# A change to a kernel

A Trainium2 kernel in raw Bass. Each change is traced through the code before it is run; then its result is given, and at the end why.

## The inputs

From the reference program:

~~~python
kernel_name = 'mk_recurrent_d1_jaxref_r8_3ca12a'
~~~

The reference program's inputs, by name, type and shape:

~~~text
L0_attn_x: float32 [8, 512, 128]
L0_attn_ln1_w: float32 [128]
L0_attn_ln1_b: float32 [128]
L0_attn_in_proj_w: float32 [644, 128]
L0_attn_conv_w: float32 [384, 4]
L0_attn_conv_b: float32 [384]
L0_attn_dt_bias: float32 [4]
L0_attn_A_log: float32 [4]
L0_attn_D: float32 [4]
L0_attn_norm_w: float32 [256]
L0_attn_out_proj_w: float32 [128, 256]
L0_attn_ln2_w: float32 [128]
L0_attn_ln2_b: float32 [128]
L0_attn_mlp_w1: float32 [512, 128]
L0_attn_mlp_b1: float32 [512]
L0_attn_mlp_w2: float32 [128, 512]
L0_attn_mlp_b2: float32 [128]
L0_ffn_n1_w: float32 [128]
L0_ffn_n2_w: float32 [128]
L0_ffn_wq: float32 [128, 128]
L0_ffn_wk: float32 [128, 128]
L0_ffn_wv: float32 [128, 128]
L0_ffn_wo: float32 [128, 128]
L0_ffn_qn_w: float32 [8]
L0_ffn_kn_w: float32 [8]
L0_ffn_gate_w: float32 [4, 128]
L0_ffn_e0_up: float32 [256, 128]
L0_ffn_e0_down: float32 [128, 256]
L0_ffn_e1_w1: float32 [256, 128]
L0_ffn_e1_w2: float32 [256, 128]
L0_ffn_e1_down: float32 [128, 256]
L0_ffn_e2_l1: float32 [256, 128]
L0_ffn_e2_l2: float32 [256, 256]
L0_ffn_e2_l3: float32 [256, 256]
L0_ffn_e2_l4: float32 [128, 256]
L0_ffn_e3_down: float32 [128, 128]
L0_ffn_e3_up: float32 [256, 128]
L0_ffn_e3_out: float32 [128, 256]
~~~

## The kernel

This version passes the check below. Parts that the changes do not touch are left out, as marked.

~~~python
from contextlib import ExitStack
import concourse.bass as bass
from concourse import mybir
F32 = mybir.dt.float32
F32R = mybir.dt.float32r
BF16 = mybir.dt.bfloat16
ALU = mybir.AluOpType
ACT = mybir.ActivationFunctionType
AX = mybir.AxisListType
P = 128
B, L, D = 8, 512, 128
T = L // P
NH, HP, NS = 4, 64, 64
DI = NH * HP
CONV = DI + 2 * NS
TAPS = 4
AH, HD = 16, 8
G = 4
# ... lines 19 to 21 left out
EPS = 1e-5
EPS_RMS = 1.1920929e-07
# ... lines 24 to 30 stand in the diff
                  ("gate", E), ("e0u", 256), ("e3a", 128), ("e2a", 256), ("w1", 512),
                  ("e3b", 256), ("e2b", 512), ("e2c", 512), ("e1a", 256), ("e1b", 256),
# ... lines 33 to 42 left out
def build(nc, x, weights, vectors, rows, consts, out):
    with ExitStack() as ctx:
# ... lines 45 to 48 left out
        per, lead, made = {}, {}, []
        def signal(name, per_round, ahead=0):
            sem = ctx.enter_context(nc.semaphore(name))
            per[sem.name], lead[sem.name] = per_round, ahead
            made.append(sem)
            return sem
        def at(sem, r, k):
            return (r + 2 + lead[sem.name]) * per[sem.name] + k
        W = sb("W", [P, W_TOTAL])
        vec = sb("vec", [P, V_TOTAL])
        row = sb("row", [P, R_TOTAL])
# ... lines 60 to 62 left out
        after = cst[:, 2 * P:3 * P]
        ones = cst[:, 3 * P:4 * P]
        future = cst[:, 4 * P:5 * P]
        before = cst[:, 5 * P:5 * P + 16].rearrange("p (e f) -> p e f", e=E)
        identb = sb("identb", [P, P], BF16)
        maskb = sb("maskb", [P, P], BF16)
# ... lines 69 to 92 left out
        qT = sb("qT", [P, G, L], F32R)
        kT = sb("kT", [P, G, L], F32R)
        va = sb("va", [P, T, AH, 32])
        mx = sb("mx", [P, T, G, 4])
        mhl = sb("mhl", [P, G, T, 4, 2])
        mT = sb("mT", [8, 2, L], F32R)
        pr = sb("pr", [P, 4, 2, L])
# ... lines 100 to 113 left out
        dec = sb("dec", [P, 3, T, NH])
        rs = sb("rs", [P, 2, NH, P])
        es = sb("es", [P, 2, NH, P])
        gm = sb("gm", [P, 2, P])
        wm = sb("wm", [P, 2, NH, P])
        xdt = sb("xdt", [P, 2, DI])
        xw = sb("xw", [P, 2, DI])
# ... lines 121 to 124 left out
        yz = sb("yz", [P, 2, DI])
        junk = sb("junk", [P, 2, DI])
        yss = sb("yss", [P, T])
# ... lines 128 to 144 left out
        share = pr[:].rearrange("p a h l -> p (a h) l")
        hm, h0, h2c = share[:, 0:4], share[:, 4:6], share[:, 6:8]
        h2a = rs[:].rearrange("p k h t -> p k (h t)")
        h2b = es[:].rearrange("p k h t -> p k (h t)")
        h1a = wm[:].rearrange("p k h t -> p k (h t)")
        h1 = sb("h1", [P, 2, L])
        h3a = sb("h3a", [P, L])
        h3b = sb("h3b", [P, 2, L])
# ... lines 153 to 158 stand in the diff
        wh_loaded = signal("wh_loaded", 0)
        wt_loaded = signal("wt_loaded", 0)
# ... lines 161 to 163 left out
        m_moved = [signal(f"m_moved{g}", 4 * 16) for g in range(G)]
# ... lines 165 to 168 left out
        pool_passed = signal("pool_passed", 0)
# ... lines 170 to 175 left out
        ot_ps = signal("ot_ps", G - 1)
# ... lines 177 to 183 left out
        qkT_ps = signal("qkT_ps", 2 * G)
        s_ps = signal("s_ps", G * UNITS)
# ... lines 186 to 191 stand in the diff
        y_ps = signal("y_ps", T)
        hn_ps = signal("hn_ps", T - 1)
# ... lines 194 to 200 left out
        ry_sb = signal("ry_sb", 2)
# ... lines 202 to 209 left out
        x2ss_sb = signal("x2ss_sb", 1)
# ... lines 211 to 219 left out
        dec_sb = signal("dec_sb", 1)
        seg_sb = signal("seg_sb", T)
        p_sb = signal("p_sb", G * UNITS)
        oT_sb = signal("oT_sb", G)
        yss_sb = signal("yss_sb", T)
# ... lines 225 to 230 left out
        ao_sb = signal("ao_sb", 2 * (G - 1))
# ... lines 232 to 246 left out
        mx_sb = signal("mx_sb", G * UNITS)
# ... lines 248 to 253 left out
        xdt_sb = signal("xdt_sb", T)
        gm_sb = signal("gm_sb", T)
        wm_sb = signal("wm_sb", T)
        yc_sb = signal("yc_sb", 2 * (T - 1))
        yz_sb = signal("yz_sb", T)
# ... lines 259 to 266 left out
        pm_sb = signal("pm_sb", G * UNITS)
        xw_sb = signal("xw_sb", T - 1)
        rn_sb = signal("rn_sb", 8, 1)
# ... lines 270 to 277 stand in the diff
                sp_e.sem_inc(sem, per[sem.name])
            sp_e.dma_start(xin[:], x[0].rearrange("(t p) c -> p t c", p=P)).then_inc(x_loaded, 16)
# ... lines 280 to 284 left out
            sp_e.sem_inc(xres_loaded, 16)
            sp_e.sem_inc(out_stored, 16)
# ... lines 287 to 321 left out
        def _(pe):
            def mm(o, lhsT, rhs, start=True, stop=True):
                return pe.matmul(o, lhsT, rhs, start=start, stop=stop, skip_group_check=True)
# ... lines 325 to 328 left out
            def prep_a(r):
                pe.wait_ge(xab_sb, at(xab_sb, r, 1))
                pe.wait_ge(seg_sb, at(seg_sb, r, T))
                transposes(R[1], lambda t: xa[:, t, :]).then_inc(xaT_ps, 1)
# ... lines 333 to 359 stand in the diff
                    pe.wait_ge(seg_sb, at(seg_sb, r, g))
                for t in range(T):
# ... lines 362 to 392 stand in the diff
                    if g == 0:
# ... lines 394 to 404 stand in the diff
                pe.wait_ge(yz_sb, at(yz_sb, r, g + 1))
                for t in range(T):
                    i = pe.transpose(R[3][:, t * P:(t + 1) * P], oT[:, g % 2, t * P:(t + 1) * P], ident)
                i.then_inc(ot_ps, 1)
            def cumulate(r):
                pe.wait_ge(dt_sb, at(dt_sb, r, 15))
                pe.wait_ge(mx_sb, at(mx_sb, r, 2 * UNITS - 1))
                flat = dta[:].rearrange("p c h -> p (c h)")
                for n, lhs in enumerate((upto, after, ones)):
                    i = mm(S[0][:, 0, 16 * n:16 * n + 16], lhs, flat)
                i.then_inc(cum_ps, 1)
            def segments(r, c):
                pe.wait_ge(rs_sb, at(rs_sb, r, c + 1))
                if c == 0:
                    pe.wait_ge(moe_sb, at(moe_sb, r, 4 * E))
                elif c == 1:
                    pe.wait_ge(h_sb, at(h_sb, r, 1))
                else:
                    pe.wait_ge(h_sb, at(h_sb, r, 2 * c - 1))
                mm(R[1][:, :], after, rs[:, c % 2].rearrange("p h t -> p (h t)")).then_inc(seg_ps, 1)
            def scan_inputs(r, c):
# ... lines 426 to 434 left out
                mm(R[2][:, 3 * P:4 * P], xact[0:NS, 2, s], cT[:, s]).then_inc(xt_ps, 1)
            def scan_outputs(r, c):
                s = slice(c * P, (c + 1) * P)
                pe.wait_ge(wm_sb, at(wm_sb, r, c + 1))
                pe.wait_ge(xdt_sb, at(xdt_sb, r, c + 1))
                if c == 0:
                    pe.wait_ge(moe_sb, at(moe_sb, r, 2 * E))
                else:
                    pe.wait_ge(h_sb, at(h_sb, r, 2 * c - 1))
                    pe.wait_ge(ao_sb, at(ao_sb, r, 2 * c))
# ... lines 445 to 451 left out
            def new_state(r, c):
                pe.wait_ge(xw_sb, at(xw_sb, r, c + 1))
                pe.wait_ge(gm_sb, at(gm_sb, r, c + 1))
                pe.wait_ge(seg_sb, at(seg_sb, r, c + 1))
                if c >= 1:
                    pe.wait_ge(mT_sb, at(mT_sb, r, c + 2))
                mm(R[1][0:NS, 0:DI], btok[:, c % 2, :], xw[:, c % 2, :]).then_inc(hn_ps, 1)
            def turn_y(r, c):
                pe.wait_ge(yz_sb, at(yz_sb, r, c + 1))
                pe.wait_ge(gm_sb, at(gm_sb, r, c + 1))
                for n in range(2):
                    i = pe.transpose(R[2][:, n * P:(n + 1) * P], yz[:, c % 2, n * P:(n + 1) * P], ident)
                i.then_inc(yT_ps, 1)
# ... lines 465 to 519 left out
            def stage_b(r, tail, head):
# ... lines 521 to 570 left out
                if head:
                    for n in range(2 * G):
# ... lines 573 to 576 left out
                        elif n % 2 == 0:
# ... lines 578 to 580 left out
                        transposes(bank(n % 4),
                                   lambda t: tokqk[:, t, n % 2, 4 * (n // 2):4 * (n // 2) + 4, :]
# ... lines 583 to 589 stand in the diff
                m_unit(0)
                if tail:
                    up(r, 4, "e2a", 1, x_in)
                m_unit(1)
                if tail:
                    up(r, 5, "w1", 0, [x1T[:]])
                m_unit(2)
                if tail:
                    up(r, 6, "w1", 1, [x1T[:]])
                m_unit(3)
# ... lines 600 to 604 left out
                m_unit(5)
                if tail:
                    up(r, 9, "e2b", 0, [h2a[:, 0], h2a[:, 1]], 5)
                m_unit(6)
                if tail:
                    up(r, 10, "e2b", 1, [h2a[:, 0], h2a[:, 1]])
                m_unit(7)
                if tail:
                    up(r, 11, "w1", 2, [x1T[:]])
                m_unit(8)
                if tail:
                    up(r, 12, "w1", 3, [x1T[:]])
# ... lines 617 to 645 stand in the diff
                    for t in range(T):
                        for n in range(4):
                            i = mm(R[0][:, t * P:(t + 1) * P], hm[:, n, t * P:(t + 1) * P],
                                   w("w2")[:, n * D:(n + 1) * D], n == 0, n == 3)
                    i.then_inc(mlp_ps, 1)
                if head:
                    ring_free(r, 21)
                    turn_maxima(r, 1, R[1])
                    cumulate(r)
# ... lines 655 to 702 stand in the diff
                pe.sem_inc(sem, per[sem.name])
# ... lines 704 to 719 left out
        def _(act):
# ... lines 721 to 729 left out
            def evac_maxima(r, g, o):
                act.wait_ge(mT_ps, at(mT_ps, r, g + 1))
                if g < 2:
                    act.wait_ge(m_moved[g + 2], at(m_moved[g + 2], r, 0))
                else:
                    act.wait_ge(m_moved[g - 2], at(m_moved[g - 2], r, 64))
                act.activation(mT[:, g % 2, :], o[0:8, :], ACT.Copy).then_inc(mT_sb, 1)
            def evac_values(r, g):
                act.wait_ge(pv_ps, at(pv_ps, r, UNITS * (g + 1)))
                if g == 1:
                    act.wait_ge(ot3_ps, at(ot3_ps, r, 1))
                else:
                    act.wait_ge(ot_ps, at(ot_ps, r, g - 1 if g else 0))
                act.activation(oT[:, g % 2, :], R[0][:, :], ACT.Copy).then_inc(oT_sb, 1)
            def evac_y(r, c):
                act.wait_ge(yT_ps, at(yT_ps, r, c + 1))
                act.wait_ge(op_ps, at(op_ps, r, 1))
                for n in range(2):
                    i = act.activation(yT[:, n, c * P:(c + 1) * P], R[2][:, n * P:(n + 1) * P], ACT.Copy,
                                       scale=vec[:, V_NORM + n:V_NORM + n + 1])
                i.then_inc(yT_sb, 1)
            def evac_a(r):
                act.wait_ge(xaT_ps, at(xaT_ps, r, 1))
                act.wait_ge(z_ps, at(z_ps, r, T))
                act.activation(xaT[:], R[1][:, :], ACT.Identity, bias=vec[:, V_LN1B:V_LN1B + 1],
                               scale=vec[:, V_LN1W:V_LN1W + 1]).then_inc(xaT_sb, 1)
# ... lines 756 to 775 left out
            def stage_b(r, tail, head):
# ... lines 777 to 791 left out
                if tail:
# ... lines 793 to 797 left out
                    for t in range(T):
                        i = act.activation(junk[:, t // 2, t % 2 * D:t % 2 * D + D], x2[:, t, :], ACT.Square,
                                           accum_out=x2ss[:, t:t + 1])
# ... lines 801 to 823 left out
                if head:
# ... lines 825 to 827 left out
                    act.activation(sp[:, 2], sp[:, 1], ACT.Exp, scale=-1.0).then_inc(spe_sb, 1)
                if tail:
                    act.wait_ge(gate_sb, at(gate_sb, r, 6))
                    act.wait_ge(wts_sb, at(wts_sb, r, 0))
                    act.activation(gt[:, 5], gt[:, 4], ACT.Exp).then_inc(gexp_sb, 1)
                if head:
                    act.wait_ge(e_ps, at(e_ps, r, 0))
                    for g in range(G):
                        act.wait_ge(qkT_ps, at(qkT_ps, r, 2 * g + 1))
                        act.activation(qT[:, g, :], bank(2 * g % 4), ACT.Copy).then_inc(qT_sb, 1)
                if tail:
                    act.wait_ge(moe_ps, at(moe_ps, r, 0))
                    act.wait_ge(pv_ps, at(pv_ps, r, 0))
                    act.wait_ge(seg_ps, at(seg_ps, r, 0))
                    act.wait_ge(wm_sb, at(wm_sb, r, 0))
# ... lines 843 to 869 left out
                if head:
                    act.wait_ge(z_sb, at(z_sb, r, T))
# ... lines 872 to 885 stand in the diff
                act.activation(gs[:], x2[:], ACT.Exp, scale=-1.0).then_inc(gs_sb, 1)
            def stage_a(r, tail):
# ... lines 888 to 890 left out
                act.wait_ge(yc_sb, at(yc_sb, r, 0))
# ... lines 892 to 922 stand in the diff
            for sem in act_sems:
                act.sem_inc(sem, per[sem.name])
            for sem in (ry_sb, r2_sb, r3_sb, aoT_sb, x2ss_sb, xfT_sb, x1T_sb, gexp_sb, act_up, gs_sb):
                act.sem_inc(sem, per[sem.name])
# ... lines 927 to 929 left out
            act.activation(neg_a[:], row[:, R_ALOG:R_ALOG + NH], ACT.Exp).then_inc(act_set, 1)
            evac_a(-2)
# ... lines 932 to 939 left out
            negative_exp(B - 1)
        @block.vector
        def _(dve):
# ... lines 943 to 945 left out
            def values(r, g, turned, done):
                view = R[3][:, :].rearrange("p (t j x) -> p t j x", t=T, j=4)
                dve.wait_ge(turned, at(turned, r, g + 1 if g < 3 else 1))
                dve.wait_ge(aoT_ps, at(aoT_ps, r, 1 if g < 3 else 0))
                dve.reciprocal(rden[:], view[:, :, :, HD]).then_inc(done, 1)
                dve.wait_ge(done, at(done, r, 2 * g + 1 if g < 3 else 1))
# ... lines 952 to 963 stand in the diff
                dve.tensor_copy(mhl[:, g, :, :, 0].bitcast(F32R), mx[:, :, g, :]).then_inc(mhl_sb, 1)
                dve.wait_ge(mhl_sb, at(mhl_sb, r, 2 * g + 1))
                tt(mhl[:, g, :, :, 1], mx[:, :, g, :], mhl[:, g, :, :, 0],
                   ALU.subtract).then_inc(mhl_sb, 1)
            def conv_taps(r, n, taps):
                for k in taps:
                    wk = vcol(V_CONVW + TAPS * n + k)
                    if k == TAPS - 1:
                        ts(cv[:, n], xc[:, n, k:k + L], wk, vcol(V_CONVB + n), ALU.mult,
# ... lines 973 to 977 left out
            def stats(r):
                dve.wait_ge(x_loaded, at(x_loaded, r, 16))
                for t in range(T):
                    i = dve.bn_stats(st6[:, t, :], xin[:, t, :])
                i.then_inc(stat_sb, 1)
                dve.wait_ge(stat_sb, at(stat_sb, r, 1))
                dve.sem_inc(dve_passed, 1)
                for t in range(T):
                    i = dve.bn_aggr(mv[:, t, :], st6[:, t, :])
                i.then_inc(stat_sb, 1)
            def norms(r):
                dve.wait_ge(rn_sb, at(rn_sb, r, 8))
                dve.wait_ge(xaT_ps, at(xaT_ps, r, 0))
                dve.wait_ge(xbT_ps, at(xbT_ps, r, 0))
                for t in range(T):
                    ts(xa[:, t, :], xin[:, t, :], mv[:, t, 0:1], lnv[:, 4, t:t + 1], ALU.subtract, ALU.mult)
                for t in range(T):
                    i = ts(xb[:, t, :], xin[:, t, :], mv[:, t, 0:1], lnv[:, 5, t:t + 1],
                           ALU.subtract, ALU.mult)
                i.then_inc(xab_sb, 1)
            def gate_logits(r):
                flat = [gt[:, n].rearrange("p t e -> p (t e)") for n in range(12)]
                dve.wait_ge(gate_ps, at(gate_ps, r, 1))
                dve.tensor_copy(flat[0], R[2][:, 0:T * E]).then_inc(gate_sb, 1)
                dve.wait_ge(gate_sb, at(gate_sb, r, 1))
                tt(flat[1], flat[0], flat[0], ALU.is_equal).then_inc(gate_sb, 1)
                ts(flat[2], flat[0], FMAX, -FMAX, ALU.min, ALU.max).then_inc(gate_sb, 1)
                dve.wait_ge(gate_sb, at(gate_sb, r, 3))
                tt(flat[3], flat[2], flat[1], ALU.mult).then_inc(gate_sb, 1)
# ... lines 1007 to 1071 left out
            def stage_b(r, tail, head):
# ... lines 1073 to 1111 left out
                if head:
# ... lines 1113 to 1118 left out
                    flat = sq[:].rearrange("p t a h d -> p t (a h d)")
                    tt(flat, flat, wqk[:].rearrange("p a h d -> p (a h d)").unsqueeze(1)
                       .broadcast_to([P, T, 2 * D]), ALU.mult).then_inc(nqk_sb, 1)
                    dve.wait_ge(nqk_sb, at(nqk_sb, r, 2))
                    dve.wait_ge(qkT_ps, at(qkT_ps, r, 0))
                    for a in range(2):
                        parts = tokqk[:, :, a, :, 0:2 * HD * (1 + a)]
                        dve.tensor_copy(
                            parts.rearrange("p t h (n d) -> p t h n d", d=HD)[:, :, :, ::1 + a].bitcast(F32R),
                            sq[:, :, a].unsqueeze(3).broadcast_to([P, T, AH, 2, HD])).then_inc(nqk_sb, 1)
# ... lines 1129 to 1132 left out
                if head:
                    dve.wait_ge(z_sb, at(z_sb, r, T))
                    tt(sp[:, 0], zraw[:, :, DI:DI + NH],
                       row[:, R_DTB:R_DTB + NH].unsqueeze(1).broadcast_to([P, T, NH]),
# ... lines 1137 to 1142 left out
                if head:
                    dve.wait_ge(e_ps, at(e_ps, r, 0))
                    for g in range(G):
                        dve.wait_ge(qkT_ps, at(qkT_ps, r, 2 * g + 2))
                        dve.tensor_copy(kT[:, g, :], bank((2 * g + 1) % 4)).then_inc(kT_sb, 1)
# ... lines 1148 to 1154 stand in the diff
                            conv_taps(r, 0, (1, 0))
                        if m == 2:
# ... lines 1157 to 1161 left out
                        if m == UNITS - 1:
                            split_maxima(r, 0)
                        if m == UNITS + 1 and tail:
# ... lines 1165 to 1179 left out
                for t in range(T):
                    if tail:
                        dve.wait_ge(moe_ps, at(moe_ps, r, t + 1))
                        for e in range(E):
# ... lines 1184 to 1186 left out
                                dve.wait_ge(wts_sb, at(wts_sb, r, 13))
                            stt(out=x2[:, t, MASKED:D], in0=R[(22 + t) % 4][:, e * OC:(e + 1) * OC],
# ... lines 1189 to 1195 stand in the diff
                    ts(gs[:], gs[:], 1.0, None, ALU.add).then_inc(gr_sb, 1)
                else:
                    dve.wait_ge(gr_sb, at(gr_sb, r, 1))
                    dve.reciprocal(gs[:, step - 1, :], gs[:, step - 1, :]).then_inc(gr_sb, 1)
            def scan_products(r, c):
                dve.wait_ge(xt_ps, at(xt_ps, r, c + 1))
                dve.wait_ge(y_ps, at(y_ps, r, c - 1))
                dve.wait_ge(xw_sb, at(xw_sb, r, c - 1 if c >= 2 else 0))
                dve.wait_ge(hn_ps, at(hn_ps, r, c - 1 if c >= 2 else 0))
                tt(xdt[:, c % 2, :].rearrange("p (h d) -> p h d", h=NH),
                   R[2][:, 0:DI].rearrange("p (h d) -> p h d", h=NH),
                   dt[:, c, :].unsqueeze(2).broadcast_to([P, NH, HP]), ALU.mult).then_inc(xdt_sb, 1)
                dve.tensor_copy(btok[:, c % 2, :], R[2][:, DI:DI + NS])
                tt(gm[:, c % 2, :], R[2][:, 3 * P:4 * P], upto, ALU.mult).then_inc(gm_sb, 1)
            def scan_weights(r, c):
                dve.wait_ge(seg_sb, at(seg_sb, r, c + 1))
                dve.wait_ge(gm_sb, at(gm_sb, r, c + 1))
                dve.wait_ge(y_ps, at(y_ps, r, c - 1))
                tt(wm[:, c % 2], es[:, c % 2], gm[:, c % 2, :].unsqueeze(1).broadcast_to([P, NH, P]),
                   ALU.mult).then_inc(wm_sb, 1)
            def scan_combine(r, c):
# ... lines 1217 to 1219 left out
                dve.wait_ge(yss_sb, at(yss_sb, r, c - 1))
# ... lines 1221 to 1231 left out
                tt(yz[:, c % 2, :], y, zraw[:, c, 0:DI], ALU.mult).then_inc(yz_sb, 1)
            def scan_state(r, c):
                dve.wait_ge(hn_ps, at(hn_ps, r, c + 1))
                if c == 0:
                    dve.tensor_copy(hst[:], R[1][0:NS, 0:DI]).then_inc(h_sb, 1)
                else:
                    tt(hdec[:].rearrange("p (h d) -> p h d", h=NH),
                       hst[:].rearrange("p (h d) -> p h d", h=NH),
                       dec[0:NS, 2, c, :].unsqueeze(2).broadcast_to([NS, NH, HP]),
# ... lines 1241 to 1243 left out
            def stage_a(r, tail):
                dve.wait_ge(rn_sb, at(rn_sb, r, 0))
                for t in range(T):
# ... lines 1247 to 1274 stand in the diff
                dve.sem_inc(sem, per[sem.name])
            stats(-2)
            dve.wait_ge(c_loaded, 48)
            dve.tensor_copy(identb[:], ident).then_inc(dve_set, 1)
            dve.tensor_copy(maskb[:], future).then_inc(dve_set, 1)
            for n, (col, scale) in enumerate(((R_QN, HD ** -0.5), (R_KN, 1.0))):
                ts(wqk[:, n], row[:, col:col + HD].unsqueeze(1).broadcast_to([P, AH, HD]), scale, None,
# ... lines 1282 to 1297 left out
        def _(pool):
            tt, ts = pool.tensor_tensor, pool.tensor_scalar
            def first_norms(r):
# ... lines 1301 to 1304 left out
                pool.sem_inc(pool_passed, 1)
# ... lines 1306 to 1313 left out
                pool.sem_inc(pool_passed, 1)
# ... lines 1315 to 1322 left out
            def stage_b(r, tail, head):
# ... lines 1324 to 1327 left out
                if head:
                    pool.wait_ge(xc_sb, at(xc_sb, r, 3))
                    pool.wait_ge(conv_sb, at(conv_sb, r, 0))
                    pool.sem_inc(pool_passed, 1)
# ... lines 1332 to 1334 left out
                    for i, k in enumerate((2, 1, 0)):
                        tap = V_CONVW + 4 * n + k
                        if i:
                            pool.wait_ge(conv_pool, at(conv_pool, r, 2 * i + 1))
                            pool.sem_inc(pool_passed, 1)
# ... lines 1340 to 1343 left out
            def decays(r, c, tail):
                pool.wait_ge(dt_sb, at(dt_sb, r, 15))
                if c == 0 and tail:
                    pool.wait_ge(up_ps, at(up_ps, r, 11))
                pool.wait_ge(seg_ps, at(seg_ps, r, c - 1))
                tt(rs[:, c % 2], upto.unsqueeze(1).broadcast_to([P, NH, P]),
                   dta[:, c, :].unsqueeze(2).broadcast_to([P, NH, P]), ALU.mult).then_inc(rs_sb, 1)
            def join(r):
                pool.wait_ge(gr_sb, at(gr_sb, r, 1 + T))
                tt(gs[:], x2[:], gs[:], ALU.mult).then_inc(og_sb, 1)
                pool.wait_ge(sv_sb, at(sv_sb, r, 1))
                pool.wait_ge(og_sb, at(og_sb, r, 1))
                tt(gs[:], x1[:], gs[:], ALU.mult).then_inc(og_sb, 1)
                pool.wait_ge(og_sb, at(og_sb, r, 2))
                pool.wait_ge(xres_loaded, at(xres_loaded, r, 16))
# ... lines 1359 to 1387 stand in the diff
                pool.sem_inc(sem, per[sem.name])
# ... lines 1389 to 1391 left out
            pool.memset(va[:], 0.0).then_inc(pool_set, 1)
# ... lines 1393 to 1395 left out
            pool.memset(va[:, :, :, HD:HD + 1], 1.0).then_inc(pool_set, 1)
# ... lines 1397 to 1406 left out
def kernel(**inputs):
# ... lines 1408 to 1415 left out
    blocks = {
# ... lines 1417 to 1438 left out
    def cols(v, n=1):
# ... lines 1440 to 1446 left out
    at = np.arange(P)
# ... lines 1448 to 1460 left out
~~~

## The check

Each version is built for the chip and then run in the instruction-level simulator with its race detector on. The run must end, and the outputs must be finite and agree with the reference within bounds. A version can fail by a data race, a semaphore race, a deadlock, NaN or inf, wrong values, a read of memory that it has not written, or a refusal by the build. The simulator fills memory that was never written with NaN and refuses most reads of bytes that still belong to an earlier tile. The race detector takes semaphore waits and drains, with what follows from them, as order. Queue order serves between TensorE's matmuls and transposes, except in the row-tile case below; on another engine it does not order a compute instruction's write after an earlier compute instruction's read, whatever the distance. It also counts as data races, when nothing orders them, two engines on one PSUM bank and 32-partition quadrant, reads included; two matmuls from different row tiles of one tiling mode into one bank and quadrant; and two Pool instructions in which different Q7 cores both read or both write the same 16 partitions, the cores being counted from each operand's start partition. A wait on an engine's compute instruction covers its earlier compute instructions. Most reads of SBUF or PSUM bytes last written under another tensor's name are refused, padding included.

## Change 1, to the kernel above

~~~diff
--- before.py
+++ after.py
@@ -24,7 +24,12 @@
 FMAX = 3.4028234663852886e38
 NEG = -1e30
 EXP_LN = "natural_log_exp_and_others"
-UNITS = 8
+UNIT = ((512, 512, (0, 1)), (512, 512, (2, 3)), (384, 512, (0, 1)), (384, 512, (2, 3)),
+        (256, 256, (0, 1, 2, 3)), (128, 256, (0, 1, 2, 3)))
+UNITS = len(UNIT)
+MAX_AT = {0: 12, 1: 13, 2: 14, 3: 15, 4: 16, 5: 17, 7: 18, 8: 19, 9: 20, 11: 21, 12: 22, 13: 23}
+LAST_MAX = max(MAX_AT)
+SIGMOID_AT = (5, 6, 8, 10, 12)
 W_COLS = {}
 _at = 0
 for _name, _n in (("qkv", 3 * D), ("x", CONV), ("zdt", DI + NH), ("wo", OC), ("op", 2 * D),
@@ -153,6 +158,8 @@
         gs = sb("gs", [P, T, D])
         S = [ps(f"S{i}", [P, 2, L]) for i in range(2)]
         R = [ps(f"R{i}", [P, L]) for i in range(4)]
+        S_flat = [p[:].rearrange("p b n -> p (b n)") for p in S]
+        pr_flat = [pr[:, i].rearrange("p b n -> p (b n)") for i in range(4)]
         def bank(i):
             return S[i // 2][:, i % 2, :]
         c_loaded = signal("c_loaded", 0)
@@ -186,6 +193,8 @@
         mT_ps = signal("mT_ps", G)
         e_ps = signal("e_ps", G * UNITS)
         pv_ps = signal("pv_ps", G * UNITS)
+        s_half_ps = signal("s_half_ps", 2 * G)
+        e_half_ps = signal("e_half_ps", 2 * G)
         cum_ps = signal("cum_ps", 1)
         seg_ps = signal("seg_ps", T)
         xt_ps = signal("xt_ps", T)
@@ -270,8 +279,11 @@
         og_sb = signal("og_sb", 3)
         pool_sems = made[:]
         block = ctx.enter_context(nc.Block())
-        def unit(u):
-            return u // 2, u % 2
+        def score_pair(e):
+            return e % 2 if e > LAST_MAX + 2 else 1
+        def blocks(flat, u, n=None):
+            cols, stride, heads = UNIT[u]
+            return flat.rearrange("p (h n) -> p h n", n=stride)[:, 0:len(heads), 0:n or cols]
         @block.sync
         def _(sp_e):
             for sem in (x_loaded, xres_loaded, c_moved, *m_moved, out_stored):
@@ -333,27 +345,33 @@
             def prep_b(r):
                 pe.wait_ge(xaT_sb, at(xaT_sb, r, 1))
                 transposes(R[1], lambda t: xb[:, t, :]).then_inc(xbT_ps, 1)
-            def max_scores(r, g, u):
-                i, pair = unit(u)
-                m = UNITS * g + u
-                which = u % 2 if g < 2 else 0
-                if m == 0 or m == 1:
+            def max_scores(r, m):
+                g, u = m // UNITS, m % UNITS
+                n, stride, heads = UNIT[u]
+                i = n // P - 1
+                pair = m % 2 if g < 2 else 0
+                if m < 2:
                     pe.wait_ge(qT_sb, at(qT_sb, r, G))
                     pe.wait_ge(kT_sb, at(kT_sb, r, G))
                 elif g < 2:
                     pe.wait_ge(mx_sb, at(mx_sb, r, m - 1))
+                elif m == 2 * UNITS:
+                    pe.wait_ge(dec_sb, at(dec_sb, r, 1))
                 else:
-                    pe.wait_ge(mx_sb, at(mx_sb, r, m - 1 if m == 2 * UNITS else m))
-                    if m == 2 * UNITS:
-                        pe.wait_ge(dec_sb, at(dec_sb, r, 1))
-                n = P * (i + 1)
-                for h in range(2):
-                    j = 32 * (2 * pair + h)
-                    mm(S[which][:, h, 0:n], qT[j:j + 32, g, i * P:(i + 1) * P], kT[j:j + 32, g, 0:n],
-                       True, False)
-                for h in range(2):
-                    o = mm(S[which][:, h, i * P:(i + 1) * P], identb[:], maskb[:], False, True)
-                o.then_inc(s_ps, 1)
+                    pe.wait_ge(mx_sb, at(mx_sb, r, m))
+                per_bank = L // stride
+                out = S[pair][:].rearrange("p b (h n) -> p b h n", n=stride)
+                for b in range(2):
+                    mm(out[:, b, :, i * P:(i + 1) * P], identb[:],
+                       maskb[:].unsqueeze(1).broadcast_to([P, per_bank, P]), True, False)
+                for h in range(per_bank):
+                    if h:
+                        pe.wait_ge(s_half_ps, at(s_half_ps, r, 2 * g + u - 3))
+                    for b in range(2):
+                        j = 32 * heads[b * per_bank + h]
+                        o = mm(out[:, b, h, 0:n], qT[j:j + 32, g, i * P:(i + 1) * P], kT[j:j + 32, g, 0:n],
+                               False, True)
+                    o.then_inc(s_half_ps if h < per_bank - 1 else s_ps, 1)
             def turn_maxima(r, g, o):
                 pe.wait_ge(mhl_sb, at(mhl_sb, r, 2 * g + 2))
                 if g >= 2:
@@ -362,31 +380,32 @@
                     i = pe.transpose(o[0:8, t * P:(t + 1) * P],
                                      mhl[:, g, t].rearrange("p j x -> p (j x)"), ident)
                 i.then_inc(mT_ps, 1)
-            def exp_scores(r, g, u):
-                i, pair = unit(u)
-                e = UNITS * g + u
-                which = 1 if g < 2 else u % 2
+            def exp_scores(r, e):
+                g, u = e // UNITS, e % UNITS
+                n, stride, heads = UNIT[u]
                 if e == 0:
                     pe.wait_ge(mx_sb, at(mx_sb, r, 2 * UNITS))
-                elif g < 2:
+                elif score_pair(e) == 1 == score_pair(e - 1):
                     pe.wait_ge(p_sb, at(p_sb, r, e))
-                elif e == 2 * UNITS:
+                elif score_pair(e - 2) == 1 and score_pair(e) == 0:
                     pe.wait_ge(mx_sb, at(mx_sb, r, 4 * UNITS))
-                elif e == 2 * UNITS + 1:
-                    pe.wait_ge(p_sb, at(p_sb, r, e - 1))
                 else:
                     pe.wait_ge(p_sb, at(p_sb, r, e - 1))
                 if u == 0:
                     pe.wait_ge(m_moved[g], at(m_moved[g], r, 64))
-                n = L - P * i
-                for h in range(2):
-                    j = 32 * (2 * pair + h)
-                    o = mm(S[which][:, h, 0:n], kT[j:j + 32, g, i * P:(i + 1) * P],
-                           qT[j:j + 32, g, i * P:L])
-                o.then_inc(e_ps, 1)
-            def weigh_values(r, g, u):
-                i, pair = unit(u)
-                e = UNITS * g + u
+                per_bank = L // stride
+                out = S[score_pair(e)][:].rearrange("p b (h n) -> p b h n", n=stride)
+                for h in range(per_bank):
+                    if h:
+                        pe.wait_ge(e_half_ps, at(e_half_ps, r, 2 * g + u - 3))
+                    for b in range(2):
+                        j = 32 * heads[b * per_bank + h]
+                        o = mm(out[:, b, h, 0:n], kT[j:j + 32, g, L - n:L - n + P], qT[j:j + 32, g, L - n:L])
+                    o.then_inc(e_half_ps if h < per_bank - 1 else e_ps, 1)
+            def weigh_values(r, e):
+                g, u = e // UNITS, e % UNITS
+                n, stride, heads = UNIT[u]
+                i = T - n // P
                 pe.wait_ge(pm_sb, at(pm_sb, r, e + 1))
                 pe.wait_ge(p_sb, at(p_sb, r, e + 1))
                 if u == 0:
@@ -394,11 +413,10 @@
                         pe.wait_ge(moe_sb, at(moe_sb, r, 3 * E))
                     else:
                         pe.wait_ge(oT_sb, at(oT_sb, r, g))
-                n = L - P * i
-                for h in range(2):
-                    j = 2 * pair + h
-                    o = mm(R[0][32 * j:32 * j + 32, i * P:L], va[:, i, 4 * g + j, :],
-                           pr[:, e % 4, h, 0:n], i == 0, i == T - 1)
+                p = blocks(pr_flat[e % 4], u)
+                for h, j in enumerate(heads):
+                    o = mm(R[0][32 * j:32 * j + 32, i * P:L], va[:, i, 4 * g + j, :], p[:, h, :],
+                           i == 0, i == T - 1)
                 o.then_inc(pv_ps, 1)
             def turn_values(r, g):
                 pe.wait_ge(oT_sb, at(oT_sb, r, g + 1))
@@ -583,7 +601,7 @@
                                    .rearrange("p j x -> p (j x)")).then_inc(qkT_ps, 1)
                 def m_unit(m):
                     if head:
-                        max_scores(r, m // UNITS, m % UNITS)
+                        max_scores(r, m)
                 x_in = [xfT[:]]
                 if tail:
                     up(r, 3, "e2a", 0, x_in)
@@ -617,29 +635,25 @@
                 m_unit(9)
                 if tail:
                     up(r, 13, "e2c", 0, [h2b[:, 0], h2b[:, 1]], 11)
-                m_unit(10)
                 if tail:
                     up(r, 14, "e2c", 1, [h2b[:, 0], h2b[:, 1]])
-                m_unit(11)
                 if head:
                     ring_free(r, 15)
                     turn_maxima(r, 0, R[3])
                 if tail:
                     up(r, 16, "e1a", 0, x_in)
-                m_unit(12)
+                m_unit(10)
                 if tail:
                     up(r, 17, "e1a", 1, x_in)
-                m_unit(13)
+                m_unit(11)
                 if tail:
                     up(r, 18, "e1b", 0, x_in)
-                m_unit(14)
                 if tail:
                     if head:
                         ring_free(r, 19)
                     else:
                         pe.wait_ge(act_up, at(act_up, r, 12))
                     mm(R[19 % 4][:, :], w("e1b")[:, P:2 * P], xfT[:]).then_inc(up_ps, 1)
-                m_unit(15)
                 if tail:
                     ring_free(r, 20)
                     pe.wait_ge(act_up, at(act_up, r, 13))
@@ -655,48 +669,45 @@
                 if tail:
                     experts_down(r, 0, head)
                 if head:
-                    exp_scores(r, 0, 0)
-                    max_scores(r, 2, 0)
+                    exp_scores(r, 0)
+                    max_scores(r, MAX_AT[0])
                 if tail:
                     experts_down(r, 1, head)
                 if head:
-                    exp_scores(r, 0, 1)
-                    max_scores(r, 2, 1)
+                    exp_scores(r, 1)
+                    max_scores(r, MAX_AT[1])
                 if tail:
                     experts_down(r, 2, head)
                     experts_down(r, 3, head)
             def stage_a(r):
-                for g in range(G):
-                    for u in range(UNITS):
-                        e = UNITS * g + u
-                        if e == 0:
-                            scan_inputs(r, 0)
-                            segments(r, 0)
-                        if e > 1:
-                            exp_scores(r, g, u)
-                            if g < 2:
-                                max_scores(r, g + 2, u)
-                        if e > 0:
-                            weigh_values(r, (e - 1) // UNITS, (e - 1) % UNITS)
-                        if u == 0 and g > 0:
-                            segments(r, g)
-                            scan_inputs(r, g)
-                        if u == 2:
-                            if g in (1, 2):
-                                turn_maxima(r, g + 1, R[1])
-                            if g >= 1:
-                                turn_values(r, g - 1)
-                        if u == 3:
-                            scan_outputs(r, g)
-                        if u == 4 and g < T - 1:
-                            new_state(r, g)
-                        if u == 7:
-                            turn_y(r, g)
-                        if g == 3 and u == 4:
-                            prep_a(r)
-                        if g == 3 and u == 6:
-                            prep_b(r)
-                weigh_values(r, G - 1, UNITS - 1)
+                scan_inputs(r, 0)
+                segments(r, 0)
+                for e in range(G * UNITS):
+                    g, u = e // UNITS, e % UNITS
+                    if e > 1:
+                        exp_scores(r, e)
+                        if e in MAX_AT:
+                            max_scores(r, MAX_AT[e])
+                    if e > 0:
+                        weigh_values(r, e - 1)
+                    if u == 0 and g > 0:
+                        segments(r, g)
+                        scan_inputs(r, g)
+                    if u == 2 and g >= 1:
+                        turn_values(r, g - 1)
+                    if (g, u) in ((1, 2), (2, 3)):
+                        turn_maxima(r, g + 1, R[1])
+                    if u == 3:
+                        scan_outputs(r, g)
+                    if u == 4 and g < T - 1:
+                        new_state(r, g)
+                    if u == UNITS - 1:
+                        turn_y(r, g)
+                    if (g, u) == (3, 3):
+                        prep_a(r)
+                    if (g, u) == (3, 5):
+                        prep_b(r)
+                weigh_values(r, G * UNITS - 1)
             for sem in pe_sems:
                 pe.sem_inc(sem, per[sem.name])
             for sem in (op_ps, ot3_ps, aoT_ps, wo_ps, xfT_ps, x1T_ps, gate_ps, up_ps, mlp_ps, moe_ps):
@@ -872,14 +883,11 @@
                     act.wait_ge(spa_sb, at(spa_sb, r, 1))
                     act.activation(zs, zs, ACT.Silu).then_inc(zs_sb, 1)
                     evac_maxima(r, 1, R[1])
-            def exponentiate(r, g, u):
-                i, _ = unit(u)
-                e = UNITS * g + u
-                which = 1 if g < 2 else u % 2
+            def exponentiate(r, e):
                 act.wait_ge(e_ps, at(e_ps, r, e + 1))
                 act.wait_ge(pv_ps, at(pv_ps, r, e - 3))
-                n = L - P * i
-                act.activation(pr[:, e % 4, :, 0:n], S[which][:, :, 0:n], ACT.Exp).then_inc(p_sb, 1)
+                act.activation(blocks(pr_flat[e % 4], e % UNITS), blocks(S_flat[score_pair(e)], e % UNITS),
+                               ACT.Exp).then_inc(p_sb, 1)
             def negative_exp(r):
                 act.wait_ge(moe_sb, at(moe_sb, r, T * E))
                 act.wait_ge(og_sb, at(og_sb, r, 0))
@@ -892,31 +900,31 @@
                 act.wait_ge(xw_sb, at(xw_sb, r, 0))
                 act.activation(dec[:].rearrange("p a c h -> p (a c h)"), S[0][:, 0, 0:48],
                                ACT.Exp).then_inc(dec_sb, 1)
-                for g in range(G):
-                    for u in range(UNITS):
-                        exponentiate(r, g, u)
-                        if u == 0:
-                            if g > 0:
-                                evac_values(r, g - 1)
-                                evac_y(r, g - 1)
-                        if u == (1 if g == 0 else 0):
-                            act.wait_ge(seg_ps, at(seg_ps, r, g + 1))
-                            act.wait_ge(wm_sb, at(wm_sb, r, g - 1))
-                            act.activation(es[:, g % 2].rearrange("p h t -> p (h t)"), R[1][:, :],
-                                           ACT.Exp).then_inc(seg_sb, 1)
-                        if u == 2 and g in (1, 2):
-                            evac_maxima(r, g + 1, R[1])
-                        if u == 5:
-                            act.wait_ge(yz_sb, at(yz_sb, r, g + 1))
-                            act.wait_ge(ry_sb, at(ry_sb, r, 1))
-                            act.wait_ge(yss_sb, at(yss_sb, r, g - 1))
-                            act.wait_ge(x2ss_sb, at(x2ss_sb, r, 1))
-                            act.activation(junk[:, g % 2, :], yz[:, g % 2, :], ACT.Square,
-                                           accum_out=yss[:, g:g + 1]).then_inc(yss_sb, 1)
-                        if u == 3 and g == 0 and tail:
-                            negative_exp(r)
-                        if u == 5 and g == 3:
-                            evac_a(r)
+                for e in range(G * UNITS):
+                    g, u = e // UNITS, e % UNITS
+                    exponentiate(r, e)
+                    if u == 0:
+                        if g > 0:
+                            evac_values(r, g - 1)
+                            evac_y(r, g - 1)
+                    if u == (1 if g == 0 else 0):
+                        act.wait_ge(seg_ps, at(seg_ps, r, g + 1))
+                        act.wait_ge(wm_sb, at(wm_sb, r, g - 1))
+                        act.activation(es[:, g % 2].rearrange("p h t -> p (h t)"), R[1][:, :],
+                                       ACT.Exp).then_inc(seg_sb, 1)
+                    if (g, u) in ((1, 2), (2, 3)):
+                        evac_maxima(r, g + 1, R[1])
+                    if u == 5:
+                        act.wait_ge(yz_sb, at(yz_sb, r, g + 1))
+                        act.wait_ge(ry_sb, at(ry_sb, r, 1))
+                        act.wait_ge(yss_sb, at(yss_sb, r, g - 1))
+                        act.wait_ge(x2ss_sb, at(x2ss_sb, r, 1))
+                        act.activation(junk[:, g % 2, :], yz[:, g % 2, :], ACT.Square,
+                                       accum_out=yss[:, g:g + 1]).then_inc(yss_sb, 1)
+                    if e == 3 and tail:
+                        negative_exp(r)
+                    if (g, u) == (3, 4):
+                        evac_a(r)
                 evac_y(r, T - 1)
                 evac_b(r)
                 evac_values(r, G - 1)
@@ -952,12 +960,13 @@
                 tt(ao[:, :, 32 * g:32 * g + 32].rearrange("p t (j d) -> p t j d", j=4),
                    view[:, :, :, 0:HD], rden[:].unsqueeze(3).broadcast_to([P, T, 4, HD]),
                    ALU.mult).then_inc(done, 1)
-            def maxima(r, g, u):
-                i, pair = unit(u)
-                which = u % 2 if g < 2 else 0
-                dve.wait_ge(s_ps, at(s_ps, r, UNITS * g + u + 1))
-                dve.tensor_reduce(mx[:, i, g, 2 * pair:2 * pair + 2], S[which][:, :, 0:P * (i + 1)],
-                                  AX.X, ALU.max, negate=True).then_inc(mx_sb, 1)
+            def maxima(r, m):
+                g, u = m // UNITS, m % UNITS
+                n, _, heads = UNIT[u]
+                dve.wait_ge(s_ps, at(s_ps, r, m + 1))
+                dve.tensor_reduce(mx[:, n // P - 1, g, heads[0]:heads[-1] + 1],
+                                  blocks(S_flat[m % 2 if g < 2 else 0], u), AX.X, ALU.max,
+                                  negate=True).then_inc(mx_sb, 1)
             def split_maxima(r, g):
                 dve.wait_ge(mx_sb, at(mx_sb, r, UNITS * (g + 1)))
                 dve.wait_ge(mT_ps, at(mT_ps, r, g + 1 - G))
@@ -1148,7 +1157,7 @@
                     dve.wait_ge(xc_sb, at(xc_sb, r, 3))
                     dve.wait_ge(conv_sb, at(conv_sb, r, 0))
                     for m in range(2 * UNITS):
-                        maxima(r, m // UNITS, m % UNITS)
+                        maxima(r, m)
                         if m == 0:
                             conv_taps(r, 0, (3, 2))
                         if m == 1:
@@ -1189,7 +1198,7 @@
                                 scalar=wts[:, t, e:e + 1], in1=x2[:, t, MASKED:D],
                                 op0=ALU.mult, op1=ALU.add).then_inc(moe_sb, 1)
                     if head and t < 2:
-                        maxima(r, 2, t)
+                        maxima(r, MAX_AT[t])
             def sigmoid(r, step):
                 if step == 0:
                     dve.wait_ge(gs_sb, at(gs_sb, r, 1))
@@ -1247,28 +1256,28 @@
                     i = ts(xn[:, t, :], xin[:, t, :], mv[:, t, 0:1], lnv[:, 1, t:t + 1],
                            ALU.subtract, ALU.mult)
                 i.then_inc(xn_sb, 1)
-                for g in range(G):
-                    for u in range(UNITS):
-                        if 0 < g < 2 or g == 0 and u >= 2:
-                            maxima(r, g + 2, u)
-                        if u == (1 if g == 0 else 0):
-                            scan_products(r, g)
-                        if u == (2 if g == 0 else 1):
-                            scan_weights(r, g)
-                        if tail and (g, u) in ((0, 6), (0, 7), (1, 1), (1, 4), (1, 7)):
-                            sigmoid(r, ((0, 6), (0, 7), (1, 1), (1, 4), (1, 7)).index((g, u)))
-                        if u == 2 and g >= 1:
-                            values(r, g - 1, ot_ps, ao_sb)
-                        if u == 4:
-                            scan_combine(r, g)
-                        if u == 5 and g < T - 1:
-                            scan_state(r, g)
-                        if u == 6 and g == 1:
-                            stats(r)
-                        if u == 5 and g == 2:
-                            norms(r)
-                    if g < 2:
-                        split_maxima(r, g + 2)
+                for e in range(G * UNITS):
+                    g, u = e // UNITS, e % UNITS
+                    if e in MAX_AT and e > 1:
+                        maxima(r, MAX_AT[e])
+                        if MAX_AT[e] % UNITS == UNITS - 1:
+                            split_maxima(r, MAX_AT[e] // UNITS)
+                    if u == (1 if g == 0 else 0):
+                        scan_products(r, g)
+                    if u == (2 if g == 0 else 1):
+                        scan_weights(r, g)
+                    if u == 2 and g >= 1:
+                        values(r, g - 1, ot_ps, ao_sb)
+                    if u == 4:
+                        scan_combine(r, g)
+                    if u == 5 and g < T - 1:
+                        scan_state(r, g)
+                    if e in SIGMOID_AT and tail:
+                        sigmoid(r, SIGMOID_AT.index(e))
+                    if (g, u) == (1, 5):
+                        stats(r)
+                    if (g, u) == (2, 4):
+                        norms(r)
             for sem in dve_sems:
                 dve.sem_inc(sem, per[sem.name])
             for sem in (ao3_sb, x1_sb, ln2_sb, x2_sb, xf_sb, x1n_sb, gate_sb, wts_sb, h1_sb, sv_sb, moe_sb, gr_sb):
@@ -1359,29 +1368,28 @@
                 tt(xres[:], gs[:], xres[:], ALU.add).then_inc(og_sb, 1)
             def stage_a(r, tail):
                 decays(r, 0, tail)
-                for g in range(G):
-                    for u in range(UNITS):
-                        e = UNITS * g + u
-                        pool.wait_ge(p_sb, at(p_sb, r, e + 1))
-                        pool.sem_inc(pool_passed, 1)
-                        keep = pr[:, e % 4, :, 0:P]
-                        pool.affine_select(out=keep, in_=keep, compare_op=ALU.is_ge, fill=0.0, base=0,
-                                           pattern=[[0, 2], [1, P]], channel_multiplier=-1)\
-                            .then_inc(pm_sb, 1)
-                        if u == 1 and g < T - 1:
-                            pool.wait_ge(xdt_sb, at(xdt_sb, r, g + 1))
-                            pool.wait_ge(dec_sb, at(dec_sb, r, 1))
-                            pool.wait_ge(hn_ps, at(hn_ps, r, g - 1 if g >= 2 else 0))
-                            tt(xw[:, g % 2, :].rearrange("p (h d) -> p h d", h=NH),
-                               xdt[:, g % 2, :].rearrange("p (h d) -> p h d", h=NH),
-                               dec[:, 1, g, :].unsqueeze(2).broadcast_to([P, NH, HP]),
-                               ALU.mult).then_inc(xw_sb, 1)
-                        if u == 4 and g < T - 1:
-                            decays(r, g + 1, tail)
-                        if u == 0 and g == 2 and tail:
-                            join(r)
-                        if u == 1 and g == 2:
-                            first_norms(r)
+                for e in range(G * UNITS):
+                    g, u = e // UNITS, e % UNITS
+                    pool.wait_ge(p_sb, at(p_sb, r, e + 1))
+                    pool.sem_inc(pool_passed, 1)
+                    keep = blocks(pr_flat[e % 4], u, P)
+                    pool.affine_select(out=keep, in_=keep, compare_op=ALU.is_ge, fill=0.0, base=0,
+                                       pattern=[[0, len(UNIT[u][2])], [1, P]], channel_multiplier=-1)\
+                        .then_inc(pm_sb, 1)
+                    if u == 1 and g < T - 1:
+                        pool.wait_ge(xdt_sb, at(xdt_sb, r, g + 1))
+                        pool.wait_ge(dec_sb, at(dec_sb, r, 1))
+                        pool.wait_ge(hn_ps, at(hn_ps, r, g - 1 if g >= 2 else 0))
+                        tt(xw[:, g % 2, :].rearrange("p (h d) -> p h d", h=NH),
+                           xdt[:, g % 2, :].rearrange("p (h d) -> p h d", h=NH),
+                           dec[:, 1, g, :].unsqueeze(2).broadcast_to([P, NH, HP]),
+                           ALU.mult).then_inc(xw_sb, 1)
+                    if u == 3 and g < T - 1:
+                        decays(r, g + 1, tail)
+                    if u == 0 and g == 2 and tail:
+                        join(r)
+                    if u == 1 and g == 2:
+                        first_norms(r)
             for sem in pool_sems:
                 pool.sem_inc(sem, per[sem.name])
             for sem in (x1b_sb, og_sb):
~~~

### Trace

1. Hunks in order.
- Constants: UNITS 8 to 6; units 4 and 5 hold four heads at stride 256; MAX_AT, LAST_MAX = 13, SIGMOID_AT.
- `S_flat`, `pr_flat`: flat views, same tensors.
- New semaphores `s_half_ps`, `e_half_ps`, 8 per round.
- `score_pair`, `blocks`.
- `max_scores`: mask matmul first, start True; scores accumulate with start False; S[0], S[1].
- `exp_scores`: new wait branches, two heads per bank.
- `weigh_values`: up to four heads into R[0].
- PE stage_b: m_unit 12 to 15 removed, 10 and 11 moved.
- PE stage_a: flat loop, turn_maxima, prep_a, prep_b moved; R[1], R[3].
- ACT: `exponentiate`, evac_maxima, evac_a moved.
- DVE: `maxima`, split_maxima, sigmoid, stats, norms moved.
- Pool: `keep` with four heads, `decays` at u == 3.

2. Counts. s_ps: m_unit 0 to 11 (m_unit(4) stands in omitted lines) plus MAX_AT values 12 to 23 gives 24 = G*UNITS. Half semaphores: units 4 and 5, one increment each, four groups, 8. The wait `2 * g + u - 3` gives 1 for (0,4), 2 for (0,5), 8 for (3,5), each the increment just issued. Both are created among the PE signals; the line forming `pe_sems` is left out.

3. Do row tiles collide in `max_scores`? Unit 4: out is [p, 2, 2, 256]; `heads[b * per_bank + h]` sends rows 0 and 64 to banks 0 and 1 at h = 0, rows 32 and 96 at h = 1. The h = 1 pair waits on s_half_ps, carried by the last h = 0 matmul, and matmuls complete in order. Same-mode row tiles in one bank are therefore separated by a wait. `exp_scores` has the same shape with e_half_ps. The K = 128 mask matmul is another tiling mode than the K = 32 scores.

4. Written bits. The mask matmul with start True clears the bank's bits on all four quadrants and sets them on columns i*P to (i+1)*P of each head block (the Trainium skill, "PSUM — Partial Sum Buffer"). Unit 4, i = 1: bits at 128:256 and 384:512. The h = 0 score over 0:256 overwrites 0:128 and adds onto the mask at 128:256; h = 1 does likewise at 256:512. Unit 5, i = 0: mask at 0:128 and 256:384, scores add there. Unit 0, i = 3: mask at 384:512. In `exp_scores`, h = 1 with start True clears bits but keeps h = 0's data, and nothing accumulates afterwards. The mask output is 2 x 128 columns in one bank, rhs [P, 2, 128] with a zero step; the Trainium skill does not say whether that step is refused.

5. Coverage. Maxima: i = 3 (units 0, 1), 2 (units 2, 3), 1, 0; `mx[:, n // P - 1, g, heads[0]:heads[-1] + 1]` fills all. `weigh_values`: i = T - n//P = 0, 0, 1, 1, 2, 3; units 0 and 1 start each head's quadrant, later ones add on columns i*P:L. Key block `L - n` equals i*P. `blocks` reads only 0:n per head, bytes written by that unit; `keep` takes each head's diagonal 128 columns.

6. S ownership. `score_pair(e)` is 1 for e up to 15, then e % 2. e = 1 to 15: waits p_sb e, the previous Exp out of S[1]. e = 16: score_pair(14) = 1, own 0, waits mx_sb 24, last reduce from S[0]. e = 17: score_pair(16) = 0, else branch, p_sb 16 = Exp 15 on S[1]. e = 18: score_pair(16) = 0, else, p_sb 17 = Exp 16 on S[0]. e = 23: p_sb 22 = Exp 21. e = 0 waits mx_sb 12. For m = 12 only dec_sb remains: `cumulate` waited mx_sb 11 (m = 10, last on S[0]) and ACT's dec follows cum_ps. m of 13 and up waits mx_sb m. S is ordered throughout.

7. m_moved and deadlock. Group 2's maxima end at m = 17, e = 5; split follows; turn_maxima(2) at e = 8; exp at e = 12 needs m_moved[2]. Group 3 ends at e = 13; turn_maxima(3) at e = 15; exp 18 needs m_moved[3]. The SP issue lines are left out. In stage_b, turn_maxima(0) needs maxima(5), issued long before. DVE sigmoid at e = 5, 6, 8, 10, 12 precedes Pool `join` at e = 12; DVE e = 12 needs xt_ps(2) and seg, from PE e = 12, whose `segments(2)` needs `decays(2)` at Pool e = 9, before join. PE weigh_values(12) at e = 13 needs pm_sb 13, issued before join; weigh_values(13) at e = 14 follows join, which needs only DVE e = 12. No cycle appears.

8. R[1] order in group 2: segments(2) at e = 12, turn_maxima(3) at 15, new_state(2) at 16. turn_maxima(g = 3) waits `seg_sb at g` = 3, the es Exp of chunk 2. new_state(2) waits `mT_sb, c + 2` = 4, evac_maxima(3), issued by ACT at e = 15 after Exp 15, whose e_ps precedes it. segments(3) waits h_sb 5, in scan_state(2). Group 1: turn at e = 8 waits seg_sb 2; new_state(1) waits mT_sb 3. Does turn_maxima(2) overwrite new_state(0)'s result early? segments(1) waited h_sb 1 before it.

9. R[1] in group 3: segments(3) e = 18; prep_a at e = 21 waits seg_sb 4 and xab_sb (norms at DVE e = 16, needing rn_sb from first_norms at Pool e = 13, after stats at e = 11). evac_a at ACT e = 22; prep_b at e = 23 waits xaT_sb 1. Order xn, stats, norms is kept on DVE. Does stats at e = 11 block on x_loaded cyclically? The reload presumably follows xn_sb, but those lines are left out.

10. Swapped turn_values/turn_maxima use R[3] and R[1], independent. scan_outputs(c) at u = 3 waits ao_sb 2c from values at DVE u = 2 and wm from u = 1 or 2. turn_y at u = 5 waits yz from DVE u = 4, which needs y_ps from u = 3. turn_values(g-1) waits yz_sb g. ACT u = 5 Square waits yz, from DVE u = 4, which needs y_ps from PE u = 3, issued before.

11. `decays(g + 1)` at u = 3 writes rs[(g+1) % 2] after `seg_ps at c - 1`: c = 2 waits 1, segments(0), the last reader of slot 0. c = 1 writes rs[:, 1], aliased by h2a; `decays(0)` waited up_ps 11 earlier on Pool. pr slots: Exp e waits pv_ps e-3; across rounds 24 % 4 = 0 keeps the slots aligned, and e = 0 waits pv_ps -3, the previous round's unit 20, slot 0.

12. Removed m_units carried waits on mx_sb 11 to 14 that now have no counterpart; omitted `up` and `ring_free` lines may have leaned on them, which cannot be judged. DVE's loop `range(2 * UNITS)` has branches at m == 2, UNITS-1 and UNITS+1, and four omitted lines; a fixed index of 12 or more there would drop work, but they are not printed.

13. Forecast. No printed line yields a fault. The riskiest new access is two row tiles writing one bank in units 4 and 5, closed by `pe.wait_ge(s_half_ps, ...)` and `pe.wait_ge(e_half_ps, ...)`. Residual risks are orderings in omitted code shifted by the shorter schedule and the broadcast matmul operand. A pass is expected.

Verdict before the run: it passes the check (chance of passing: 66 in 100).

### Result

The version passed the check.

## Why change 1 passed

A near version failed with a data race:

~~~text
PsumBankConflict: PSUM bank conflict (core 0): PE WRITE(S0) and the earlier PE WRITE(S0) both use PSUM bank 0, partitions 0-31, and nothing orders them: the earlier instruction is PE instruction #69 and engine PE is only synchronized with PE instructions through #63. PSUM collision: two Tensor Engine matmuls from different row tiles (stationary operands at SBUF partitions 0 and 32, tiling mode 32x128) write the same PSUM bank quadrant (partitions 0-127 and 0-127) without ordering. The PE array runs different row tiles of one tiling mode concurrently; on trn2 this is NRT error 1004 (PSUM_COLLISION) at 4 or more fp32 columns per matmul and silently wrong sums at 1-2 columns.
[cut]
~~~

From that version to this one:

~~~diff
--- before.py
+++ after.py
@@ -26,5 +26,5 @@
 EXP_LN = "natural_log_exp_and_others"
 UNIT = ((512, 512, (0, 1)), (512, 512, (2, 3)), (384, 512, (0, 1)), (384, 512, (2, 3)),
-        (256, 256, (0, 1, 2, 3)), (128, 128, (0, 1, 2, 3)))
+        (256, 256, (0, 1, 2, 3)), (128, 256, (0, 1, 2, 3)))
 UNITS = len(UNIT)
 MAX_AT = {0: 12, 1: 13, 2: 14, 3: 15, 4: 16, 5: 17, 7: 18, 8: 19, 9: 20, 11: 21, 12: 22, 13: 23}
@@ -194,4 +194,6 @@
         e_ps = signal("e_ps", G * UNITS)
         pv_ps = signal("pv_ps", G * UNITS)
+        s_half_ps = signal("s_half_ps", 2 * G)
+        e_half_ps = signal("e_half_ps", 2 * G)
         cum_ps = signal("cum_ps", 1)
         seg_ps = signal("seg_ps", T)
@@ -359,13 +361,16 @@
                     pe.wait_ge(mx_sb, at(mx_sb, r, m))
                 per_bank = L // stride
-                for b in range(len(heads) // per_bank):
-                    out = S[pair][:, b, :].rearrange("p (h n) -> p h n", n=stride)
-                    mm(out[:, :, i * P:(i + 1) * P], identb[:],
+                out = S[pair][:].rearrange("p b (h n) -> p b h n", n=stride)
+                for b in range(2):
+                    mm(out[:, b, :, i * P:(i + 1) * P], identb[:],
                        maskb[:].unsqueeze(1).broadcast_to([P, per_bank, P]), True, False)
-                    for h in range(per_bank):
+                for h in range(per_bank):
+                    if h:
+                        pe.wait_ge(s_half_ps, at(s_half_ps, r, 2 * g + u - 3))
+                    for b in range(2):
                         j = 32 * heads[b * per_bank + h]
-                        o = mm(out[:, h, 0:n], qT[j:j + 32, g, i * P:(i + 1) * P], kT[j:j + 32, g, 0:n],
+                        o = mm(out[:, b, h, 0:n], qT[j:j + 32, g, i * P:(i + 1) * P], kT[j:j + 32, g, 0:n],
                                False, True)
-                o.then_inc(s_ps, 1)
+                    o.then_inc(s_half_ps if h < per_bank - 1 else s_ps, 1)
             def turn_maxima(r, g, o):
                 pe.wait_ge(mhl_sb, at(mhl_sb, r, 2 * g + 2))
@@ -389,9 +394,13 @@
                 if u == 0:
                     pe.wait_ge(m_moved[g], at(m_moved[g], r, 64))
-                out = blocks(S_flat[score_pair(e)], u)
-                for h, head in enumerate(heads):
-                    j = 32 * head
-                    o = mm(out[:, h, :], kT[j:j + 32, g, L - n:L - n + P], qT[j:j + 32, g, L - n:L])
-                o.then_inc(e_ps, 1)
+                per_bank = L // stride
+                out = S[score_pair(e)][:].rearrange("p b (h n) -> p b h n", n=stride)
+                for h in range(per_bank):
+                    if h:
+                        pe.wait_ge(e_half_ps, at(e_half_ps, r, 2 * g + u - 3))
+                    for b in range(2):
+                        j = 32 * heads[b * per_bank + h]
+                        o = mm(out[:, b, h, 0:n], kT[j:j + 32, g, L - n:L - n + P], qT[j:j + 32, g, L - n:L])
+                    o.then_inc(e_half_ps if h < per_bank - 1 else e_ps, 1)
             def weigh_values(r, e):
                 g, u = e // UNITS, e % UNITS
~~~

Units 4 and 5 put two heads, each a 32-row stationary tile, into one PSUM bank. The rule stands in the check and in the Trainium skill, "PSUM — Partial Sum Buffer": matmuls from different row tiles of one tiling mode must not write one bank and quadrant unordered. The message agrees with the page on error 1004.

The near version looped `for h in range(per_bank)` inside each bank with no wait. The message names S0, bank 0, partitions 0 and 32. That is likely unit 4 of `max_scores`, m = 4, `pair` 0, heads 0 and 1. Before change 1, `S[which][:, h, 0:n]` gave each head its own bank.

This version issues h = 0 into both banks (rows 0 and 64), then `pe.wait_ge(s_half_ps, at(s_half_ps, r, 2 * g + u - 3))`, then rows 32 and 96. The count runs from 1 at (0, 4) to 8 at (3, 5). The increment sits on the last h = 0 matmul, and a wait on it covers the earlier one. `e_half_ps` does the same in `exp_scores`; the message, as cut, does not show the near version's conflict there.

Stride 256 for unit 5 keeps `per_bank` at 2. Stride 128 put four heads into one bank, which one wait would not separate.

The trace in hindsight. The forecast was right. Step 3 decided it.

Step 7, "DVE e = 12 needs xt_ps(2) and seg": `scan_products` has no seg_sb wait; `scan_weights(r, 2)` waits on it at e = 13. Step 7, join "needs only DVE e = 12": it also waits sv_sb 1, og_sb and xres_loaded 16. Step 12, "four omitted lines": five follow `if m == 2:`.

Steps 2 (m_unit(4), `pe_sems`), 6 (ACT's wait on cum_ps), 7 (m_moved), 8 (h_sb 5), 9 (x reload) and 12 rested on left-out lines. The pass settles these doubts and step 4's zero-step rhs for the build and simulator; the chip is not run.

To carry over. When a change packs several heads with 32-row stationary operands into one PSUM bank, list each matmul's bank and stationary start partition. Check that a semaphore wait or an explicit drain stands between any two different row tiles of one tiling mode that share a bank and quadrant, since TensorE queue order does not separate them.
